# A change to a kernel

A Trainium2 kernel in raw Bass. Each change is traced through the code before it is run; then its result is given, and at the end why.

## The inputs

From the reference program:

~~~python
kernel_name = 'mk_conv_attn_hybrid_d4_conv_nchw512_r4_acbb0f'
~~~

The reference program's inputs, by name, type and shape:

~~~text
x: float32 [16, 128, 16, 16]
L0_conv_conv_w: float32 [32, 128, 1, 1]
L0_conv_conv_b: float32 [32]
L0_conv_conv_k_w: float32 [1, 2, 1, 1]
L0_conv_conv_k_b: float32 [1]
L0_conv_conv_k2_w: float32 [1, 2, 1, 1]
L0_conv_conv_k2_b: float32 [1]
L0_conv_conv_kernel_w: float32 [25, 1, 1, 1]
L0_conv_conv_kernel_b: float32 [25]
L0_conv_conv_kernel2_w: float32 [9, 1, 1, 1]
L0_conv_conv_kernel2_b: float32 [9]
L0_conv_adap_bias: float32 [32]
L0_conv_atrous_bias: float32 [32]
L0_conv_fuse_w: float32 [128, 64, 1, 1]
L0_conv_fuse_b: float32 [128]
L2_attn_Wq: float32 [128, 128]
L2_attn_bq: float32 [128]
L2_attn_Wk: float32 [128, 128]
L2_attn_bk: float32 [128]
L2_attn_Wv: float32 [128, 128]
L2_attn_bv: float32 [128]
L2_attn_Wo: float32 [128, 128]
L2_attn_bo: float32 [128]
L2_ffn_router_w: float32 [8, 128]
L2_ffn_w_gate: float32 [8, 128, 256]
L2_ffn_w_up: float32 [8, 128, 256]
L2_ffn_w_down: float32 [8, 256, 128]
L3_attn_Wq: float32 [128, 128]
L3_attn_Wkv: float32 [256, 128]
L3_ffn_Wg: float32 [128, 8]
L3_ffn_W: float32 [8, 128, 512]
L3_ffn_V: float32 [8, 128, 512]
L3_ffn_W2: float32 [8, 512, 128]
~~~

## The kernel

This version passes the check below. Parts that the changes do not touch are left out, as marked.

~~~python
from contextlib import ExitStack
import concourse.bass as bass
from concourse import mybir
F32 = mybir.dt.float32
F32R = mybir.dt.float32r
U32 = mybir.dt.uint32
I32 = mybir.dt.int32
ALU = mybir.AluOpType
ACT = mybir.ActivationFunctionType
AX_X = mybir.AxisListType.X
P = 128
N, C, H, W = 16, 128, 16, 16
PIX = H * W
TOK = N * PIX
# ... lines 15 to 45 left out
class Step:
    def __init__(self, i, c, width):
        self.i, self.c, self.width = i, c, width
    def __add__(self, d):
        return Step(self.i, self.c + d, self.width)
    @property
    def n(self):
        return self.width * self.i + self.c
    @property
    def round(self):
        return self.i + self.c // self.width
    @property
    def b(self):
        return self.c % 2
    @property
    def b4(self):
        return self.c % 4
    @property
    def reuses(self):
        return not (isinstance(self.i, int) and self.c < self.width)
def pipeline(eng, stages, items, width=4):
    lags = [lag for lag, _ in stages]
    start, end = max(lags) + width, items - 1 + min(lags)
    rounds = (end - start) // width
    def step(at, known=None):
        for lag, body in stages:
            item = None if known is None else known - lag
            if item is None or 0 <= item < items:
                body(at + -lag, item == 0, item == items - 1)
    for s in range(min(lags), start):
        step(Step(0, s, width), s)
    with eng.Fori(0, rounds) as i:
        for c in range(width):
# ... lines 79 to 84 stand in the diff
    Kit.used.clear()
    with nc.Block() as block:
        @block.gpsimd
        def _(pool):
            nc.gpsimd.sem_clear(range(numbers[0], numbers[-1] + 1))
def channel_means(nc, step, stats, out):
    step(nc.vector.tensor_tensor(out, stats[:, :, 1], stats[:, :, 4], ALU.add))
    return nc.vector.tensor_scalar(out, out, 0.5, None, ALU.mult)
def variances(nc, step, stats, tmp, out, count):
    step(nc.vector.tensor_tensor(tmp, stats[:, :, 1], stats[:, :, 4], ALU.subtract))
    step(nc.vector.scalar_tensor_tensor(tmp, tmp, 0.25, tmp, ALU.mult, ALU.mult))
    step(nc.vector.tensor_tensor(out, stats[:, :, 2], stats[:, :, 5], ALU.add))
    return nc.vector.scalar_tensor_tensor(out, out, 1.0 / count, tmp, ALU.mult, ALU.add)
def adaptive_conv(nc, top, x_dram, cw_dram, cb_dram, f1_dram, f2_dram, fuse_dram, ab_dram, fb_dram,
                  taps_dram, scal_dram):
    X, ps = top.X, top.ps
    with ExitStack() as ctx:
        k = Kit(nc, ctx)
        xn = top.T[:].rearrange("p t c -> p (t c)")
        cw = k.sb("cw", [P, P])
        cb = k.sb("cb", [P, 1])
        f1 = k.sb("f1", [P, P])
        f2 = k.sb("f2", [P, P])
        fuse = k.sb("fuse", [2 * CM, P])
        ab = k.sb("ab", [2 * CM, 1])
        fb = k.sb("fb", [P, 1])
        taps = k.sb("taps", [P, 4, TAP_TILES])
        scal = k.sb("scal", [P, 6])
        gavg = top.gavg
        stats = k.sb("stats", [P, N, 6])
# ... lines 115 to 145 left out
        def _(sp):
            for i in range(4):
                sp.dma_start(X[:, i * (TOK // 4):(i + 1) * (TOK // 4)],
                             x_dram[:, i * (TOK // 4):(i + 1) * (TOK // 4)]).then_inc(x_in[i], 16)
            for dst, src in ((cw, cw_dram), (cb, cb_dram), (f1, f1_dram), (f2, f2_dram), (fuse, fuse_dram),
                             (ab, ab_dram), (fb, fb_dram)):
                sp.dma_start(dst[:], src).then_inc(w_in, 16)
            sp.dma_start(taps[:], taps_dram).then_inc(taps_in, 16)
            sp.dma_start(scal[:], scal_dram.partition_broadcast(P)).then_inc(taps_in, 16)
# ... lines 155 to 170 left out
        def _(act):
# ... lines 172 to 175 left out
            def normed(pair):
# ... lines 177 to 181 left out
            def features(pair, b):
# ... lines 183 to 190 left out
            def lone_taps(pair):
                for a in range(2):
                    n = 2 * pair + a
                    act.wait_ge(wimg_used, n + 1)
                    for t in LONE:
                        last = nc.scalar.activation(wimg[:, a, t, :], f1[:], ACT.Copy,
                                                    scale=gk[:, 0, bass.ds(n, 1), t])
                    last.then_inc(lone_ready, 1)
            for pair in range(2):
                normed(pair)
# ... lines 201 to 203 left out
            with act.Fori(0, N // 4 - 1) as i:
                for b in range(2):
                    features(2 * i + b, b)
                    normed(2 * i + b + 2)
                    lone_taps(2 * i + b)
            for b in range(2):
                features(N // 2 - 2 + b, b)
                lone_taps(N // 2 - 2 + b)
        @block.tensor
        def _(pe):
# ... lines 214 to 223 left out
            def features(pair, b):
# ... lines 225 to 238 left out
            for b in range(2):
                features(b, b)
            keep_warm(nc, top, 3, 7, xn)
            with pe.Fori(0, N // 4 - 1) as i:
                for b in range(2):
# ... lines 244 to 247 left out
                    features(pair + 2, b)
# ... lines 249 to 254 left out
        def _(dve):
# ... lines 256 to 277 left out
            step(nc.vector.tensor_tensor(dev[:], mean_c[:], top.mean[:], ALU.subtract))
# ... lines 279 to 282 left out
            step(nc.vector.tensor_tensor(pooled[:], mean_c[:], top.mean[:], ALU.subtract))
# ... lines 284 to 341 left out
def box_conv(nc, top, load_next):
    X, T, ps = top.X, top.T, top.ps
    PH, PW = H + 2, W + 2
    with ExitStack() as ctx:
# ... lines 346 to 363 left out
        def _(sp):
            load_next(sp)
        @block.scalar
        def _(act):
# ... lines 368 to 371 left out
            def normed(at, first, last):
# ... lines 373 to 377 left out
            def tokens(at, first, last):
                act.wait_ge(tok_ps, at.n + 5)
                nc.scalar.activation(T[:, bass.ds(2 * at.n, 2), :].rearrange("p t c -> p (t c)"),
                                     ps[:, at.b4, 0:2 * P], ACT.Copy).then_inc(tok_ready, 1)
            pipeline(act, [(-2, normed), (1, tokens)], N)
        @block.gpsimd
        def _(pool):
# ... lines 385 to 390 left out
            pipeline(pool, [(0, middle)], N)
        @block.tensor
        def _(pe):
# ... lines 394 to 409 left out
            pipeline(pe, [(0, transpose)], N)
        @block.vector
        def _(dve):
# ... lines 413 to 419 left out
            step(nc.vector.tensor_tensor(dev[:], mean_c[:], top.mean[:], ALU.subtract))
# ... lines 421 to 434 left out
            def statistics(at, first, last):
                dve.wait_ge(tok_ready, at.n + 5)
                token_statistics(nc, top, at.n)
            pipeline(dve, [(0, row_sums), (3, statistics)], N)
def keep_warm(nc, top, products, bank, rhs=None):
    rhs = top.T[:].rearrange("p t c -> p (t c)") if rhs is None else rhs
    for _ in range(products):
# ... lines 442 to 447 left out
        step = Chain(dve, chain)
# ... lines 449 to 460 left out
def image_loop(eng, body):
    body(0, 0, True, False)
    with eng.Fori(0, (N - 2) // 2) as i:
        for b in (1, 2):
            body(2 * i + b, b % 2, False, False)
    body(N - 1, (N - 1) % 2, False, True)
class AttentionWeights:
    def __init__(self, k):
# ... lines 469 to 476 left out
        self.loaded = k.sem("attention_weights_in")
    def load(self, sp, wq, wk, wv, wo, bq, bk, bv, bo):
        for dst, src in ((self.wq, wq), (self.wk, wk)):
            sp.dma_start(dst[:].rearrange("p g c -> p (g c)"), src).then_inc(self.loaded, 16)
        for dst, src in ((self.wv, wv), (self.wo, wo), (self.bq, bq), (self.bk, bk), (self.bv, bv)):
            sp.dma_start(dst[:], src).then_inc(self.loaded, 16)
        for t in range(2):
            sp.dma_start(self.bo[:, t, :], bo.partition_broadcast(P)).then_inc(self.loaded, 16)
def softmax_attention(nc, top, weights):
# ... lines 486 to 490 left out
    with ExitStack() as ctx:
# ... lines 492 to 494 left out
        w_in = weights.loaded
# ... lines 496 to 538 left out
        def periods(eng, body):
            for n in range(2):
                body(n, n % 2, n)
            with eng.Fori(0, (N - 6) // 2) as i:
                for c in (2, 3):
                    body(2 * i + c, c % 2, None)
            for n in range(N - 4, N):
                body(n, n % 2, n)
# ... lines 547 to 551 left out
        def _(pool):
# ... lines 553 to 557 left out
            def splits(m, b, fresh=False):
# ... lines 559 to 565 left out
                nc.gpsimd.tensor_tensor(qa[:, b], q32[:, b], q_low[:], ALU.subtract).then_inc(qa_ready, 1)
# ... lines 567 to 571 left out
                nc.gpsimd.tensor_tensor(kl[:], k32[:, b], ka[:, b], ALU.subtract).then_inc(kl_ready, 1)
# ... lines 573 to 578 left out
            def normed(m, b):
                wait_apart(pool, xT_ps, m - 1, passed_pool)
                of_tile = lambda v: v[:, bass.ds(2 * m, 2)].unsqueeze(2).broadcast_to([P, 2, C])
                nc.gpsimd.tensor_tensor(xn[:, b], T[:, bass.ds(2 * m, 2), :], of_tile(top.ln_mean),
                                        ALU.subtract).then_inc(centred, 1)
# ... lines 584 to 587 left out
            normed(2, 0)
            def period(n, b, known):
                if image_exists(known, 3):
                    normed(n + 3, 1 - b)
# ... lines 592 to 595 left out
        def _(act):
# ... lines 597 to 601 left out
            def transposed(m, b):
                act.wait_ge(xT_ps, m + 1)
                nc.scalar.activation(xT[:, b, :], XT, ACT.Copy).then_inc(xT_ready, 1)
# ... lines 605 to 614 left out
            def values(m, b, first=False):
# ... lines 616 to 618 left out
                nc.scalar.activation(vaug[:, b, :, :, 1:1 + HD],
                                     V.rearrange("p (t h d) -> p t h d", t=2, d=HD), ACT.Copy).then_inc(v_ready, 1)
# ... lines 621 to 626 left out
            def unnormed(n):
                act.wait_ge(pv_ps, 2 * n + 2)
                nc.scalar.activation(heads_T[:], PV, ACT.Copy).then_inc(headsT_ready, 1)
# ... lines 630 to 822 left out
        def _(dve):
# ... lines 824 to 834 left out
            def normed(m, b):
                for t in range(2):
                    last = nc.vector.tensor_scalar(
                        xn[:, b, t, :], T[:, 2 * m + t, :],
                        top.ln_mean[:, 2 * m + t:2 * m + t + 1], top.ln_rstd[:, 2 * m + t:2 * m + t + 1],
                        ALU.subtract, ALU.mult)
# ... lines 841 to 851 left out
            def normalise(n):
# ... lines 853 to 859 left out
            def add_output(n):
                dve.wait_ge(out_ps, n + 1)
                dve.wait_ge(bo_added, n + 1)
                t = T[:, bass.ds(2 * n, 2), :].rearrange("p t c -> p (t c)")
                nc.vector.tensor_tensor(t, OUT, t, ALU.add).then_inc(tok_ready, 1)
            def statistics(n):
                dve.wait_ge(tok_ready, n + 1)
                token_statistics(nc, top, n)
            normed(0, 0)
            normed(1, 1)
# ... lines 870 to 874 left out
            def period(n, b, known):
# ... lines 876 to 881 left out
                if known != 0:
                    normalise(n - 1)
# ... lines 884 to 889 left out
                if known != 0:
                    add_output(n - 1)
                if image_exists(known, 1):
                    queries_low(n + 1, 1 - b, 0)
                if known != 0:
                    statistics(n - 1)
            periods(dve, period)
            normalise(N - 1)
            add_output(N - 1)
            statistics(N - 1)
def token_statistics(nc, top, n):
    for a in range(2):
        t = 2 * n + a
        last = nc.vector.bn_stats(top.ln_stats[:, bass.ds(t, 1), :].rearrange("p a s -> p (a s)"),
                                  top.T[:, bass.ds(t, 1), :].rearrange("p a c -> p (a c)"))
    return last
class Moe:
    E, TOP = 8, 2
    SLOT_TILES = (TOP * TOK + E * (P - 1)) // P
    def __init__(self, nc, k, hidden, tag):
        self.F = hidden
        self.tag = tag
        self.split = 2 * hidden > 512
        if self.split:
            self.w_high, self.w_low = (k.sb(f"{tag}_{s}", [P, self.E, 2 * hidden], F32R) for s in ("w_high", "w_low"))
        else:
            self.w_in = k.sb(f"{tag}_w_in", [P, self.E, 2 * hidden])
        self.w_out = k.sb(f"{tag}_w_out", [P, self.E, hidden // P, C])
        self.gather = k.sb(f"{tag}_gather", [P, self.SLOT_TILES], U32)
        self.scatter = k.sb(f"{tag}_scatter", [P, self.SLOT_TILES], U32)
        self.expert = k.sb(f"{tag}_expert", [P, self.SLOT_TILES], I32)
        self.weight = k.sb(f"{tag}_weight", [P, self.TOP, TILES])
        self.weights_in = k.sem(f"{tag}_weights_in")
        self.xn_dram = nc.dram_tensor(f"{tag}_normed", [TOK, C], F32, kind="Internal").ap()
        self.by_slot = not self.split
        if self.by_slot:
            self.slots = k.sb(f"{tag}_slots", [P, self.TOP, TILES], U32)
# ... lines 927 to 932 stand in the diff
        self.raw = k.sb("raw_weights", [P, 2, moe.F])
        self.loaded = [k.sem(f"raw_in{b}") for b in range(2)]
        self.high_ready, self.low_ready = k.sem("w_high_rd"), k.sem("w_low_rd")
    def piece(self, w, j):
        return w[:, j // 2, (j % 2) * self.moe.F:(j % 2 + 1) * self.moe.F]
    def load(self, sp, j):
# ... lines 939 to 950 stand in the diff
    EPS = 1e-6
    AW = C + NH
    with ExitStack() as ctx:
        k = Kit(nc, ctx)
        wq = k.sb("e_wq", [P, C])
        wkv = k.sb("e_wkv", [P, 2 * C])
        own = k.sb("e_own", [P, AW])
        xn = k.sb("e_xn", [P, 2, 2, C])
        xT = k.sb("e_xT", [P, 2, PIX])
        q_exp = k.sb("e_q_exp", [P, PIX])
        q_neg = k.sb("e_q_neg", [P, PIX])
        q = k.sb("e_q", [P, 2, PIX])
        k_exp = k.sb("e_k_exp", [P, 2, C])
        k_neg = k.sb("e_k_neg", [P, 2, C])
        kf = k.sb("e_k", [P, 2, 2, C])
        v = k.sb("e_v", [P, 2, 2, AW])
        kv = k.sb("e_kv", [P, 2, AW])
        inv = k.sb("e_inv", [P, 2, NH])
        heads = k.sb("e_heads", [P, 2, 2, C])
        w_in, chain, chain_pool, own_ready, ones_ready = (
            k.sem(f"e_{s}") for s in ("w_in", "chain", "chain_pool", "own_rd", "ones_rd"))
        xn_ready, xT_ps, xT_ready, q_ps, kv_ps, q_parts, kv_parts, qf_ready, kf_ready = (
            k.sem(f"e_{s}") for s in ("xn_rd", "xT_ps", "xT_rd", "q_ps", "kv_ps", "q_parts", "kv_parts",
                                      "qf_rd", "kf_rd"))
        shift = k.sb("e_shift", [P, 4, 2])
        rstd = k.sb("e_rstd", [P, 4, 2])
        stats = k.sb("e_stats", [P, 2, 6])
        mean_var = k.sb("e_mean_var", [P, 4, 2, 2])
        neg_mean = k.sb("e_neg_mean", [P, 4, 2])
        ys = k.sb("e_ys", [P, 4, 2, moe.TOP, C])
        ys_in = [k.sem(f"e_ys_in{b}") for b in range(4)]
        log_var = k.sb("e_log_var", [P, 2])
        log_ready = k.sem("e_log_rd")
        ys_read, first_added, stats_ready, aggregated, var_ready, rstd_ready, ln_ready = (
# ... lines 985 to 991 left out
        SUM = lambda b: ps[:, 4 * b + 2, 0:AW]
        OUT = lambda b: ps[:, 4 * b + 3, 0:2 * AW].rearrange("p (t c) -> p t c", t=2)
        block = ctx.enter_context(nc.Block())
        @block.sync
        def _(sp):
            sp.dma_start(wq[:], wq_dram).then_inc(w_in, 16)
            sp.dma_start(wkv[:], wkv_dram).then_inc(w_in, 16)
        @block.gpsimd
        def _(pool):
            step = Chain(pool, chain_pool)
            nc.gpsimd.memset(v[:, :, :, C:], 1.0).then_inc(ones_ready, 1)
            step(nc.gpsimd.memset(own[:], 1.0))
            for cols, within in ((own[:, 0:C].rearrange("p (h d) -> p h d", d=HD), [[0, HD]]), (own[:, C:], [])):
                step(nc.gpsimd.affine_select(out=cols, in_=cols, compare_op=ALU.is_ge, fill=0.0, base=0,
                                             pattern=[[-HD, NH]] + within, channel_multiplier=1))
                step(nc.gpsimd.affine_select(out=cols, in_=cols, compare_op=ALU.is_ge, fill=0.0, base=HD - 1,
                                             pattern=[[HD, NH]] + within, channel_multiplier=-1))
            nc.gpsimd.memset(top.pool_scratch[:], 0.0).then_inc(own_ready, 1)
            pool.sem_inc(tok_ready, 2)
            def gather(m, t):
                if m >= 4 and t == 0:
                    pool.wait_ge(ys_read, m - 3)
                for c in range(moe.TOP):
                    nc.gpsimd.indirect_dma_start(
                        ys[:, m % 4, t, c, :], None, moe.y_dram,
                        bass.IndirectOffsetOnAxis(ap=moe.slots[:, c, 2 * m + t:2 * m + t + 1],
                                                  axis=0)).then_inc(ys_in[m % 4], 16)
            def add_output(n):
                pool.wait_ge(heads_ready, n + 3)
                t = T[:, 2 * n:2 * n + 2, :]
                nc.gpsimd.tensor_tensor(t, t, heads[:, n % 2], ALU.add).then_inc(tok_ready, 1)
# ... lines 1023 to 1034 stand in the diff
            act.wait_ge(ones_ready, 1)
            act.sem_inc(q_parts, 2)
            act.sem_inc(kv_parts, 2)
            def norm_factors(at, first, last):
                act.wait_ge(var_ready, at.n + 1)
                nc.scalar.activation(log_var[:], mean_var[:, at.b4, :, 1], ACT.Ln, bias=top.eps5[:]).then_inc(log_ready, 1)
                act.wait_ge(log_ready, at.n + 1)
                nc.scalar.activation(rstd[:, at.b4, :], log_var[:], ACT.Exp, scale=-0.5).then_inc(rstd_ready, 1)
                act.wait_ge(rstd_ready, at.n + 1)
                for t in range(2):
                    ins = nc.scalar.activation(shift[:, at.b4, t:t + 1], neg_mean[:, at.b4, t:t + 1], ACT.Copy,
                                               scale=rstd[:, at.b4, t:t + 1])
                ins.then_inc(ln_ready, 1)
            def normed(at, first, last):
                act.wait_ge(ln_ready, at.n + 1)
                act.wait_ge(xT_ps, at.n + 1)
                for t in range(2):
                    ins = nc.scalar.activation(
                        xn[:, at.b, t, :], T[:, bass.ds(2 * at.n + t, 1), :].rearrange("p t c -> p (t c)"), ACT.Identity,
                        bias=shift[:, at.b4, t:t + 1], scale=rstd[:, at.b4, t:t + 1])
                ins.then_inc(xn_ready, 1)
            def transposed(at, first, last):
                act.wait_ge(xT_ps, at.n + 3)
                nc.scalar.activation(xT[:, at.b, :], XT(at.b), ACT.Copy).then_inc(xT_ready, 1)
            def parts(at, first, last):
                act.wait_ge(q_ps, at.n + 1)
                act.wait_ge(qf_ready, at.n + 2)
                nc.scalar.activation(q_neg[:], Q(at.b), ACT.Relu, scale=-1.0).then_inc(q_neg_ready, 1)
                act.wait_ge(kv_ps, at.n + 1)
                act.wait_ge(kf_ready, at.n + 2)
                nc.scalar.activation(k_neg[:], KV(at.b)[:, :, 0, :], ACT.Relu, scale=-1.0).then_inc(k_neg_ready, 1)
                act.wait_ge(q_neg_ready, at.n + 1)
                nc.scalar.activation(q_exp[:], q_neg[:], ACT.Exp, scale=-1.0).then_inc(q_parts, 1)
                act.wait_ge(sum_ps, at.n + 1)
# ... lines 1069 to 1075 stand in the diff
            pe.sem_inc(xT_ps, 2)
            pe.sem_inc(sum_ps, 2)
            pe.sem_inc(out_ps, 2)
            def transpose(at, first, last):
                pe.wait_ge(xn_ready, at.n + 1)
                pe.wait_ge(qf_ready, at.n + 1)
                for t in range(2):
                    ins = nc.tensor.transpose(XT(at.b)[:, t * P:(t + 1) * P], xn[:, at.b, t, :], ident[:])
                ins.then_inc(xT_ps, 1)
            def project(at, first, last):
                pe.wait_ge(xT_ready, at.n + 1)
                pe.wait_ge(kf_ready, at.n + 1)
                nc.tensor.matmul(Q(at.b), wq[:], xT[:, at.b, :], start=True, stop=True).then_inc(q_ps, 1)
                for t in range(2):
                    ins = nc.tensor.matmul(KV(at.b)[:, t].rearrange("p w c -> p (w c)"),
                                           xT[:, at.b, t * P:(t + 1) * P], wkv[:], start=True, stop=True)
                ins.then_inc(kv_ps, 1)
            def sum_tokens(at, first, last):
                pe.wait_ge(kf_ready, at.n + 3)
                pe.wait_ge(sum_ready, at.n + 1)
                for t in range(2):
                    ins = nc.tensor.matmul(SUM(at.b), kf[:, at.b, t, :], v[:, at.b, t, :], start=(t == 0), stop=(t == 1))
                ins.then_inc(sum_ps, 1)
            def output(at, first, last):
                pe.wait_ge(sum_ready, at.n + 3)
                pe.wait_ge(heads_ready, at.n + 1)
                for t in range(2):
                    ins = nc.tensor.matmul(OUT(at.b)[:, t, :], q[:, at.b, t * P:(t + 1) * P], kv[:, at.b, :],
                                           start=True, stop=True)
                ins.then_inc(out_ps, 1)
            pipeline(pe, [(-1, transpose), (0, project), (2, output), (1, sum_tokens)], N, 2)
        @block.vector
        def _(dve):
            dve.wait_ge(own_ready, 1)
            for s in (qf_ready, kf_ready, sum_ready, heads_ready):
                dve.sem_inc(s, 2)
            def moe_output(at, first, last):
                of_tile = lambda t: T[:, bass.ds(2 * at.n + t, 1), :].rearrange("p t c -> p (t c)")
                dve.wait_ge(ys_in[at.b4], 16 * 2 * moe.TOP * (at.round + 1))
                for c in range(moe.TOP):
                    for t in range(2):
                        ins = nc.vector.scalar_tensor_tensor(
                            of_tile(t), ys[:, at.b4, t, c, :], moe.weight[:, c, bass.ds(2 * at.n + t, 1)], of_tile(t),
                            ALU.mult, ALU.add)
                    ins.then_inc((first_added, ys_read)[c], 1)
                    dve.wait_ge((first_added, ys_read)[c], at.n + 1)
                for t in range(2):
# ... lines 1123 to 1128 stand in the diff
                dve.wait_ge(aggregated, at.n + 1)
                nc.vector.tensor_scalar(neg_mean[:, at.b4, :], mean_var[:, at.b4, :, 0], -1.0, None,
                                        ALU.mult).then_inc(var_ready, 1)
            def features(at, first, last):
                dve.wait_ge(q_parts, at.n + 3)
                dve.wait_ge(out_ps, at.n + 1)
                nc.vector.scalar_tensor_tensor(q[:, at.b, :], Q(at.b), 0.0, q_exp[:], ALU.max,
                                               ALU.add).then_inc(qf_ready, 1)
                dve.wait_ge(kv_parts, at.n + 3)
                nc.vector.scalar_tensor_tensor(kf[:, at.b], KV(at.b)[:, :, 0, :], 0.0, k_exp[:], ALU.max,
                                               ALU.add).then_inc(kf_ready, 1)
            def sums(at, first, last):
                dve.wait_ge(sum_ps, at.n + 3)
                dve.wait_ge(out_ps, at.n + 1)
                nc.vector.tensor_tensor(kv[:, at.b, :], SUM(at.b), own[:], ALU.mult).then_inc(sum_ready, 1)
            def normalise(at, first, last):
                dve.wait_ge(out_ps, at.n + 3)
                nc.vector.tensor_scalar(inv[:], OUT(at.b)[:, :, C:], EPS, None, ALU.add).then_inc(inv_ready, 1)
                dve.wait_ge(inv_ready, 2 * at.n + 1)
                nc.vector.reciprocal(inv[:], inv[:]).then_inc(inv_ready, 1)
                dve.wait_ge(inv_ready, 2 * at.n + 2)
                dve.wait_ge(tok_ready, at.n + 1)
                for t in range(2):
                    ins = nc.vector.tensor_tensor(
                        heads[:, at.b, t, :].rearrange("p (h d) -> p h d", d=HD),
                        OUT(at.b)[:, t, 0:C].rearrange("p (h d) -> p h d", d=HD),
                        inv[:, t, :].unsqueeze(2).broadcast_to([P, NH, HD]), ALU.mult)
                ins.then_inc(heads_ready, 1)
# ... lines 1157 to 1163 stand in the diff
    TABLE = SLOT_TILES + SLOT_TILES % 2
    GROUP = 4
    NEVER = 4.0 * TOK
    def group_loop(eng, body):
        groups = TILES // GROUP
        body(0, 0, True, False)
        with eng.Fori(0, (groups - 2) // 2) as i:
            for b in (1, 2):
                body(2 * i + b, b % 2, False, False)
        body(groups - 1, (groups - 1) % 2, False, True)
    tag = moe.tag
    with ExitStack() as ctx:
        k = Kit(nc, ctx)
        sb = lambda name, shape, dt=F32: k.sb(f"{tag}_{name}", shape, dt)
        sem = lambda *names: [k.sem(f"{tag}_{s}") for s in names]
        router = sb("router", [P, E])
        xn = top.X[:].rearrange("p (t c) -> p t c", c=C)
        xT = sb("xT", [P, 2, GROUP * P])
        logits = sb("logits", [P, TILES, E])
        rest = sb("rest", [P, TILES, E])
        same = sb("same", [P, TILES, E])
        chosen = sb("chosen", [P, 2, TILES, E])
        both = sb("both", [P, TILES, E])
        best = sb("best", [P, 2, TILES])
        rank = sb("rank", [P, TILES])
        ratio = sb("ratio", [P, TILES])
        scan = sb("scan", [P, 2, TILES, E])
        total = sb("total", [P, TILES, E])
        place = sb("place", [P, TILES, E])
        beyond = sb("beyond", [P, E, TILES])
# ... lines 1194 to 1200 left out
        passed = sb("passed", [P, SLOT_TILES, E])
        tile_expert = sb("tile_expert", [P, SLOT_TILES])
# ... lines 1203 to 1206 left out
        before = sb("before", [P, P])
# ... lines 1208 to 1211 left out
        found = sb("found", [P, 2, SLOT_TILES])
        token = sb("token", [P, SLOT_TILES])
        empty = sb("empty", [P, SLOT_TILES])
        target = sb("target", [P, SLOT_TILES])
# ... lines 1216 to 1227 left out
        def _(sp):
            sp.dma_start(router[:], router_dram).then_inc(router_in, 16)
            groups = moe.xn_dram.rearrange("(p g t) c -> g p t c", p=P, t=GROUP)
            for g in range(TILES // GROUP):
                sp.wait_ge(xn_ready, g + 1)
                sp.dma_start(groups[g], xn[:, g * GROUP:(g + 1) * GROUP, :]).then_inc(xn_stored, 16)
            if not moe.split:
                sp.dma_start(moe.w_in[:], w_in_dram).then_inc(moe.weights_in, 16)
            sp.dma_start(moe.w_out[:], w_out_dram).then_inc(moe.weights_in, 16)
            sp.wait_ge(xn_stored, 16 * (TILES // GROUP))
# ... lines 1238 to 1250 left out
        def _(act):
            norm_on_scalar(act)
            act.sem_inc(logit_ready, 2)
            def copy_group(g, b):
                act.wait_ge(xT_ps, g + 1)
                act.wait_ge(logit_ps, g + 1)
                nc.scalar.activation(xT[:, b, :], ps[:, b, :], ACT.Copy).then_inc(xT_ready, 1)
            def copy_logits(g, b):
                act.wait_ge(logit_ps, g + 3)
                nc.scalar.activation(logits[:, bass.ds(g * GROUP, GROUP), :].rearrange("p t e -> p (t e)"),
                                     ps[:, 2 + b, 0:GROUP * E], ACT.Copy).then_inc(logit_ready, 1)
# ... lines 1262 to 1272 left out
            def columns(g, b, first, last):
                act.wait_ge(tile_ready, g + 1)
                act.wait_ge(table_ps, g + 1)
                for t in range(GROUP):
                    ins = nc.scalar.activation(column[:, b, t], tile_hot[:, b, t], ACT.Copy,
# ... lines 1278 to 1323 left out
        def _(dve):
            step = Chain(dve, chain)
            norm_on_vector(dve)
            with dve.Fori(0, 2) as i:
                for t in range(TILES // 2):
                    tile = i * (TILES // 2) + t
                    ins = nc.vector.tensor_scalar(
                        xn[:, bass.ds(tile, 1), :].rearrange("p t c -> p (t c)"),
                        T[:, bass.ds(tile, 1), :].rearrange("p t c -> p (t c)"),
                        top.ln_mean[:, bass.ds(tile, 1)], top.ln_rstd[:, bass.ds(tile, 1)], ALU.subtract, ALU.mult)
# ... lines 1334 to 1348 left out
            nc.vector.tensor_tensor(rank[:], best[:, 1], best[:, 0], ALU.subtract).then_inc(gap_ready, 1)
# ... lines 1350 to 1362 left out
            sums, shift = used[:], 1
            for i in range(3):
                dst = ends[:, i % 2]
                nc.vector.tensor_copy(dst[:, 0:shift], sums[:, 0:shift])
                step(nc.vector.tensor_tensor(dst[:, shift:], sums[:, shift:], sums[:, 0:E - shift], ALU.add))
                sums, shift = dst, 2 * shift
            step(nc.vector.tensor_tensor(base[:], sums, used[:], ALU.subtract))
            step(nc.vector.tensor_tensor(place[:], src, total[:], ALU.subtract))
# ... lines 1371 to 1394 left out
            step(nc.vector.tensor_tensor(passed[:], up_to[:, 0:SLOT_TILES].unsqueeze(2).broadcast_to([P, SLOT_TILES, E]),
                                         sums.unsqueeze(1).broadcast_to([P, SLOT_TILES, E]), ALU.is_ge))
# ... lines 1397 to 1403 left out
            step(nc.vector.tensor_copy(found[:], FOUND[:, :, 0:SLOT_TILES]))
            step(nc.vector.tensor_tensor(token[:], found[:, 0], found[:, 1], ALU.add))
            nc.vector.tensor_scalar(moe.gather[:], token[:], 1.0, 0.0, ALU.subtract, ALU.max)
# ... lines 1407 to 1410 left out
def experts(nc, top, moe, split=None):
    ps, ident = top.ps, top.ident
    F, SLOT_TILES = moe.F, moe.SLOT_TILES
    CHUNKS = F // P
    tag = moe.tag
    with ExitStack() as ctx:
# ... lines 1417 to 1420 left out
        xgT = sb("xgT", [P, 2, P], F32R if moe.split else F32)
        xgT_low = sb("xgT_low", [P, 2, P], F32R)
        silu = sb("silu", [P, 2, F])
        h = sb("h", [P, 2, F])
        hT = sb("hT", [P, 2, F])
        y = sb("y", [P, 4, C])
        gathered, scattered = (sem(*(f"{s}{b}" for b in range(4))) for s in ("gathered", "scattered"))
        xg_ps, xg_ready, gu_ps, silu_ready, h_ready, h_ps, hT_ready, y_ps, y_ready = sem(
            "xg_ps", "xg_rd", "gu_ps", "silu_rd", "h_rd", "h_ps", "hT_rd", "y_ps", "y_rd")
        xg_copied = sem("xg_copied")[0]
        if not moe.split:
            xg_copied = xg_ready
        GATE = lambda b: ps[:, 2 * b, 0:F]
        UP = lambda b: ps[:, 2 * b + 1, 0:F] if moe.split else ps[:, 2 * b, F:2 * F]
        XT = lambda b: ps[:, 6, b * P:(b + 1) * P]
        HT = lambda b: ps[:, 4 + b, 0:F]
        Y = lambda b: ps[:, 7, b * C:(b + 1) * C]
        block = ctx.enter_context(nc.Block())
        @block.gpsimd
        def _(pool):
            def gather(n):
                pool.wait_ge(xg_ps, n + 1)
                nc.gpsimd.indirect_dma_start(
                    xg[:, n % 4, :], None, moe.xn_dram,
                    bass.IndirectOffsetOnAxis(ap=moe.gather[:, n:n + 1], axis=0)).then_inc(gathered[n % 4], 16)
            def scatter(n):
                pool.wait_ge(y_ready, n + 3)
                nc.gpsimd.indirect_dma_start(
                    moe.y_dram, bass.IndirectOffsetOnAxis(ap=moe.scatter[:, n:n + 1], axis=0),
                    y[:, n % 4, :], None, bounds_check=TOK * moe.TOP - 1,
                    oob_is_err=False).then_inc(scattered[n % 4], 16)
            for step in range(-3, SLOT_TILES + 2):
                if step + 3 < SLOT_TILES:
# ... lines 1454 to 1469 stand in the diff
        def _(pe):
            keep_warm(nc, top, 3, 7)
            pe.wait_ge(moe.weights_in, (1 if moe.split else 2) * 16)
            pe.sem_inc(xg_ps, 4)
            pe.sem_inc(h_ps, 2)
            pe.sem_inc(gu_ps, 2)
            pe.sem_inc(y_ps, 2)
            expert = [pe.alloc_register(f"{tag}_expert{b}") for b in range(4)]
            nc.disable_value_cache = True
            def expert_of(at):
                return bass.RuntimeValue.of_register_unchecked(expert[at.b4]).with_bounds(min_val=0, max_val=moe.E - 1)
            def load_expert(at, first, last):
                pe.reg_load(expert[at.b4], moe.expert[0:1, bass.ds(at.n, 1)])
            def transpose_x(at, first, last):
                pe.wait_ge(gathered[at.b4], 16 * (at.round + 1))
                pe.wait_ge(xg_ready, at.n + 1)
                nc.tensor.transpose(XT(at.b), xg[:, at.b4, :], ident[:]).then_inc(xg_ps, 1)
            def gate_up(at, first, last):
                pe.wait_ge(xg_ready, at.n + 2)
                pe.wait_ge(h_ready, at.n + 1)
                of_expert = lambda w: w[:, bass.ds(expert_of(at), 1), :].rearrange("p e f -> p (e f)")
                if not moe.split:
                    ins = nc.tensor.matmul(ps[:, 2 * at.b, 0:2 * F], xgT[:, at.b, :], of_expert(moe.w_in),
                                           start=True, stop=True)
                else:
                    passes = ((xgT, moe.w_high), (xgT, moe.w_low), (xgT_low, moe.w_high))
                    for i, (x, w) in enumerate(passes):
                        for o, cols in ((GATE(at.b), slice(0, F)), (UP(at.b), slice(F, 2 * F))):
                            ins = nc.tensor.matmul(o, x[:, at.b, :], of_expert(w)[:, cols],
                                                   start=(i == 0), stop=(i == len(passes) - 1))
                ins.then_inc(gu_ps, 1)
            def transpose_h(at, first, last):
                pe.wait_ge(h_ready, at.n + 3)
                pe.wait_ge(hT_ready, at.n + 1)
                for c in range(CHUNKS):
                    ins = nc.tensor.transpose(HT(at.b)[:, c * P:(c + 1) * P], h[:, at.b, c * P:(c + 1) * P], ident[:])
                ins.then_inc(h_ps, 1)
            def down(at, first, last):
                pe.wait_ge(hT_ready, at.n + 3)
                pe.wait_ge(y_ready, at.n + 2)
                for c in range(CHUNKS):
                    ins = nc.tensor.matmul(Y(at.b), hT[:, at.b, c * P:(c + 1) * P],
                                           moe.w_out[:, bass.ds(expert_of(at), 1), c, :].rearrange("p e c -> p (e c)"),
                                           start=(c == 0), stop=(c == CHUNKS - 1))
                ins.then_inc(y_ps, 1)
            pipeline(pe, [(0, gate_up), (-1, load_expert), (-1, transpose_x), (1, transpose_h), (2, down)], SLOT_TILES)
            nc.disable_value_cache = False
        @block.scalar
        def _(act):
            if not moe.split:
                act.sem_inc(xg_ready, 1)
            act.sem_inc(hT_ready, 2)
            def gate(at, first, last):
                act.wait_ge(gu_ps, at.n + 3)
                act.wait_ge(h_ready, at.n + 1)
                nc.scalar.activation(silu[:, at.b, :], GATE(at.b), ACT.Silu).then_inc(silu_ready, 1)
            def copy_x(at, first, last):
                act.wait_ge(xg_ps, at.n + 5)
                nc.scalar.activation(xgT[:, at.b, :], XT(at.b), ACT.Copy).then_inc(xg_copied, 1)
            def copy_h(at, first, last):
# ... lines 1530 to 1536 stand in the diff
            dve.sem_inc(y_ready, 2)
            def hidden(at, first, last):
                dve.wait_ge(silu_ready, at.n + 1)
                dve.wait_ge(h_ps, at.n + 1)
                nc.vector.tensor_tensor(h[:, at.b, :], UP(at.b), silu[:, at.b, :], ALU.mult).then_inc(h_ready, 1)
            def result(at, first, last):
                dve.wait_ge(y_ps, at.n + 3)
                if at.reuses:
                    dve.wait_ge(scattered[at.b4], 16 * at.round)
                nc.vector.tensor_copy(y[:, at.b4, :], Y(at.b)).then_inc(y_ready, 1)
            def low_x(at, first, last):
                dve.wait_ge(xg_copied, at.n + 1)
                dve.wait_ge(gu_ps, at.n + 1)
                nc.vector.tensor_tensor(xgT_low[:, at.b, :], XT(at.b), xgT[:, at.b, :],
                                        ALU.subtract).then_inc(xg_ready, 1)
            low = []
# ... lines 1553 to 1559 stand in the diff
        k = Kit(nc, ctx)
        tag = moe.tag
        PARTS = 8
        STEP = TILES // PARTS
        ys = k.sb(f"{tag}_ys", [P, TILES, moe.TOP, C])
        ys_in = [k.sem(f"{tag}_ys_in{i}") for i in range(PARTS)]
        scaled, first_added, added, stored = (
            k.sem(f"{tag}_{s}") for s in ("scaled", "first_added", "added", "stored"))
        block = ctx.enter_context(nc.Block())
        @block.sync
        def _(sp):
            parts = moe.y_dram.rearrange("(p i t c) d -> i p t c d", t=STEP, p=P, c=moe.TOP)
            for i in range(PARTS):
                sp.dma_start(ys[:, i * STEP:(i + 1) * STEP], parts[i]).then_inc(ys_in[i], 16)
            if out is not None:
                out_parts = out.rearrange("(i t p) c -> i p t c", t=STEP, p=P)
                for i in range(PARTS):
                    sp.wait_ge(added, i + 1)
                    sp.dma_start(out_parts[i], T[:, i * STEP:(i + 1) * STEP, :]).then_inc(stored, 16)
                sp.wait_ge(stored, 16 * PARTS)
        @block.scalar
        def _(act):
            for i in range(PARTS):
                act.wait_ge(ys_in[i], 16)
                for t in range(i * STEP, (i + 1) * STEP):
                    ins = nc.scalar.activation(ys[:, t, 1], ys[:, t, 1], ACT.Copy, scale=moe.weight[:, 1, t:t + 1])
                ins.then_inc(scaled, 1)
        @block.gpsimd
        def _(pool):
            for i in range(PARTS):
                tiles = slice(i * STEP, (i + 1) * STEP)
# ... lines 1591 to 1594 left out
        def _(dve):
            def statistics(i):
# ... lines 1597 to 1599 left out
            for i in range(PARTS):
# ... lines 1601 to 1605 left out
                if out is None and i > 0:
                    statistics(i - 1)
            if out is None:
                statistics(PARTS - 1)
# ... lines 1610 to 1625 left out
def layouts(i):
    import numpy as np
    i = {k: np.asarray(v) for k, v in i.items()}
# ... lines 1629 to 1674 left out
    def expert_weights(gate, up, down):
        e, f, c = down.shape
        return (np.concatenate([gate, up], axis=2).transpose(1, 0, 2),
# ... lines 1678 to 1682 left out
    return {k: np.ascontiguousarray(v) for k, v in out.items()}
def program(nc, d, out):
    Kit.used.clear()
    with ExitStack() as ctx:
        top = Top(nc, ctx)
        adaptive_conv(nc, top, *[d[n] for n in ("x", "cw", "cb", "f1", "f2", "fuse", "ab", "fb", "taps", "scal")])
        with ExitStack() as attention:
            weights = AttentionWeights(Kit(nc, attention))
            box_conv(nc, top, lambda sp: weights.load(
                sp, *[d[n] for n in ("wq", "wk", "wv", "wo", "bq", "bk", "bv", "bo")]))
# ... lines 1693 to 1705 left out
def kernel(**inputs):
# ... lines 1707 to 1710 left out
    drams = {name: nc.dram_tensor(f"in_{name}", a.shape, mybir.dt.from_np(a.dtype), kind="ExternalInput").ap()
             for name, a in laid_out.items()}
    out = nc.dram_tensor("out_tokens", (TOK, C), F32, kind="ExternalOutput").ap()
    program(nc, drams, out)
    r = _run(nc, [{f"in_{name}": a for name, a in laid_out.items()}], core_ids=[0])
    tokens = r.results[0]["out_tokens"]
    return tokens.reshape(N, PIX, C).transpose(0, 2, 1).reshape(N, C, H, W)
~~~

## The check

Each version is built for the chip and then run in the instruction-level simulator with its race detector on. The run must end, and the outputs must be finite and agree with the reference within bounds. A version can fail by a data race, a semaphore race, a deadlock, NaN or inf, wrong values, a read of memory that it has not written, or a refusal by the build. The simulator fills memory that was never written with NaN and refuses most reads of bytes that still belong to an earlier tile. The race detector takes semaphore waits and drains, with what follows from them, as order. Queue order serves between TensorE's matmuls and transposes, except in the row-tile case below; on another engine it does not order a compute instruction's write after an earlier compute instruction's read, whatever the distance. It also counts as data races, when nothing orders them, two engines on one PSUM bank and 32-partition quadrant, reads included; two matmuls from different row tiles of one tiling mode into one bank and quadrant; and two Pool instructions in which different Q7 cores both read or both write the same 16 partitions, the cores being counted from each operand's start partition. A wait on an engine's compute instruction covers its earlier compute instructions. Most reads of SBUF or PSUM bytes last written under another tensor's name are refused, padding included.

## Change 1, to the kernel above

~~~diff
--- before.py
+++ after.py
@@ -79,6 +79,12 @@
             step(Step(i, start + c, width))
     for s in range(start + width * rounds, items + max(lags)):
         step(Step(0, s, width), s)
+def written_out(stages, items):
+    lags = [lag for lag, _ in stages]
+    for s in range(min(lags), items + max(lags)):
+        for lag, body in stages:
+            if 0 <= s - lag < items:
+                body(Step(0, s - lag, 4), s == lag, s - lag == items - 1)
 def clear_semaphores(nc):
     numbers = sorted(s.num for s in Kit.used)
     assert numbers[-1] - numbers[0] + 1 == len(numbers)
@@ -927,6 +933,7 @@
         rows = self.SLOT_TILES * P if self.by_slot else TOK * self.TOP
         self.y_dram = nc.dram_tensor(f"{tag}_results", [rows, C], F32, kind="Internal").ap()
 class WeightSplit:
+    EVERY = 4
     def __init__(self, nc, k, moe, w_in_dram):
         self.nc, self.moe, self.dram = nc, moe, w_in_dram
         self.pieces = 2 * moe.E
@@ -939,12 +946,22 @@
         if j >= 2:
             sp.wait_ge(self.low_ready, j - 1)
         sp.dma_start(self.raw[:, j % 2, :], self.piece(self.dram, j)).then_inc(self.loaded[j % 2], 16)
-    def divide(self, pool, j):
-        raw, high = self.raw[:, j % 2, :], self.piece(self.moe.w_high, j)
-        pool.wait_ge(self.loaded[j % 2], 16 * (j // 2 + 1))
-        self.nc.gpsimd.tensor_copy(high, raw).then_inc(self.high_ready, 1)
-        pool.wait_ge(self.high_ready, j + 1)
-        self.nc.gpsimd.tensor_tensor(self.piece(self.moe.w_low, j), raw, high, ALU.subtract).then_inc(self.low_ready, 1)
+    def high(self, act):
+        def body(at, first, last):
+            j = at.n // self.EVERY
+            if at.n % self.EVERY == 0 and j < self.pieces:
+                act.wait_ge(self.loaded[j % 2], 16 * (j // 2 + 1))
+                self.nc.scalar.activation(self.piece(self.moe.w_high, j), self.raw[:, j % 2, :],
+                                          ACT.Copy).then_inc(self.high_ready, 1)
+        return body
+    def low(self, dve):
+        def body(at, first, last):
+            j = at.n // self.EVERY
+            if at.n % self.EVERY == 2 and j < self.pieces:
+                dve.wait_ge(self.high_ready, j + 1)
+                self.nc.vector.tensor_tensor(self.piece(self.moe.w_low, j), self.raw[:, j % 2, :],
+                                             self.piece(self.moe.w_high, j), ALU.subtract).then_inc(self.low_ready, 1)
+        return body
 def linear_attention(nc, top, wq_dram, wkv_dram, moe):
     T, ps, ident = top.T, top.ps, top.ident
     NH, HD = 8, 16
@@ -1023,12 +1040,12 @@
             for m in range(2):
                 for t in range(2):
                     gather(m, t)
-            for m in range(N + 5):
+            for m in range(N + 6):
                 if m + 2 < N:
                     for t in range(2):
                         gather(m + 2, t)
-                if m >= 5:
-                    add_output(m - 5)
+                if m >= 6:
+                    add_output(m - 6)
         @block.scalar
         def _(act):
             nc.scalar.preload_act_table_set("natural_log_exp_and_others")
@@ -1069,7 +1086,7 @@
                 nc.scalar.activation(v[:, at.b, :, 0:C], KV(at.b)[:, :, 1, :], ACT.Copy)
                 act.wait_ge(k_neg_ready, at.n + 1)
                 nc.scalar.activation(k_exp[:], k_neg[:], ACT.Exp, scale=-1.0).then_inc(kv_parts, 1)
-            pipeline(act, [(-1, transposed), (0, parts), (-3, norm_factors), (-2, normed)], N, 4)
+            pipeline(act, [(-1, transposed), (-3, norm_factors), (-2, normed), (0, parts)], N, 4)
         @block.tensor
         def _(pe):
             pe.wait_ge(w_in, 2 * 16)
@@ -1123,6 +1140,8 @@
                     ins = nc.vector.bn_stats(stats[:, t, :], of_tile(t))
                 ins.then_inc(stats_ready, 1)
                 dve.wait_ge(stats_ready, at.n + 1)
+                if at.reuses:
+                    dve.wait_ge(ln_ready, (at + -4).n + 1)
                 for t in range(2):
                     ins = nc.vector.bn_aggr(mean_var[:, at.b4, t, :], stats[:, t, :])
                 ins.then_inc(aggregated, 1)
@@ -1157,7 +1176,7 @@
             def statistics(at, first, last):
                 dve.wait_ge(tok_ready, at.n + 3)
                 token_statistics(nc, top, at.n)
-            pipeline(dve, [(2, normalise), (0, features), (1, sums), (-3, moe_output), (3, statistics)], N, 4)
+            pipeline(dve, [(-4, moe_output), (2, normalise), (0, features), (1, sums), (3, statistics)], N, 4)
 def route(nc, top, moe, router_dram, w_in_dram, w_out_dram):
     T, ps, ident = top.T, top.ps, top.ident
     E, SLOT_TILES = moe.E, moe.SLOT_TILES
@@ -1454,16 +1473,19 @@
                     gather(step + 3)
                 if step >= 2 and not moe.by_slot:
                     scatter(step - 2)
-                if split and step >= 2 and step % 4 == 2 and step // 4 < split.pieces:
-                    split.divide(pool, step // 4)
             for b in range(4):
                 pool.wait_ge(scattered[b], 16 * ((SLOT_TILES - b + 3) // 4))
         if moe.by_slot:
             @block.sync
             def _(sp):
+                if split:
+                    split.load(sp, 0)
+                    split.load(sp, 1)
                 for n in range(SLOT_TILES):
-                    if split and n % 4 == 0 and n // 4 < split.pieces:
-                        split.load(sp, n // 4)
+                    if split and n % 4 == 3:
+                        j = n // 4 + 2
+                        if j < split.pieces:
+                            split.load(sp, j)
                     sp.wait_ge(y_ready, n + 3)
                     sp.dma_start(moe.y_dram[n * P:(n + 1) * P, :], y[:, n % 4, :]).then_inc(scattered[n % 4], 16)
         @block.tensor
@@ -1530,7 +1552,11 @@
                 act.wait_ge(h_ps, at.n + 3)
                 act.wait_ge(y_ps, at.n + 1)
                 nc.scalar.activation(hT[:, at.b, :], HT(at.b), ACT.Copy).then_inc(hT_ready, 1)
-            pipeline(act, [(0, gate), (-1, copy_x), (1, copy_h)], SLOT_TILES)
+            stages = [(0, gate), (-1, copy_x), (1, copy_h)]
+            if split:
+                written_out(stages + [(0, split.high(act))], SLOT_TILES)
+            else:
+                pipeline(act, stages, SLOT_TILES)
         @block.vector
         def _(dve):
             dve.sem_inc(h_ready, 2)
@@ -1553,7 +1579,11 @@
             if moe.split:
                 dve.sem_inc(xg_ready, 1)
                 low = [(-1, low_x)]
-            pipeline(dve, low + [(0, hidden), (2, result)], SLOT_TILES)
+            stages = low + [(0, hidden), (2, result)]
+            if split:
+                written_out(stages + [(0, split.low(dve))], SLOT_TILES)
+            else:
+                pipeline(dve, stages, SLOT_TILES)
 def combine(nc, top, moe, out):
     T = top.T
     with ExitStack() as ctx:
~~~

### Trace

1. The hunks, in order.
 - New `written_out`: runs the stages with Python integers, `Step(0, s - lag, 4)`.
 - `WeightSplit`: `EVERY = 4`; `divide` on Pool becomes `high` on ScalarE and `low` on VectorE. Touches `raw`, `w_high`, `w_low`, `loaded`, `high_ready`, `low_ready`.
 - Linear attention, Pool: `add_output(m - 5)` becomes `add_output(m - 6)`, loop to N + 6.
 - ScalarE order: transposed, norm_factors, normed, parts (lags unchanged).
 - `moe_output`: a wait on `ln_ready` before `bn_aggr`.
 - VectorE: `moe_output` moves from lag -3 to -4 and to first place.
 - `experts`: Pool loses `divide`; SP loads pieces 0 and 1 first, then piece n//4 + 2 at n%4 == 3; ScalarE and VectorE use `written_out` when `split` is given.

2. `written_out` indices. Step(0, n, 4) gives n = 4*0 + n, round = n//4, b4 = n%4, and `reuses` is true for n >= 4. For result(4) the wait is `scattered[0] >= 16`, one store; for n = 70 it is scattered[2] >= 272, 17 stores (2, 6, ..., 66). SLOT_TILES = (8192 + 1016)//128 = 71. ScalarE lags -1..1 run s = -1..71 and VectorE lags 0..2 run s = 0..72, so every item runs once.

3. Coverage of the pieces. There are 2 * 8 = 16. high(j) is at item 4j (last 60), low(j) at 4j + 2 (last 62), both below 71. Loads: n = 3 gives j = 2, n = 7 gives 3, n = 55 gives 15, n = 59 gives 16 and is refused by `if j < split.pieces`. All 16 are loaded and divided.

4. Can SP, ScalarE and VectorE wait in a ring? SP at n = 3 runs load(2): `low_ready >= 1`, low(0) at VectorE step 2, after high(0) at ScalarE step 0, whose piece was loaded up front. VectorE step 2 also needs result(0), which needs no store. In general load at n waits for low(n//4) at VectorE step n - 1 (n%4 == 3); the result in that step is n - 3, needing store n - 7, already issued. In the other direction, high(j) at ScalarE step 4j needs load(j) at SP n = 4j - 5, which needs y_ready for result(4j - 6), at VectorE step 4j - 4. That needs ScalarE only through step 4j - 4 or so. Middle trip j = 8: load at n = 27, result(26) at step 28, high at step 32. Last: j = 15, n = 55, result(54) at step 56, high at 60. No ring.

5. Is `raw` overwritten early? load(j) waits `low_ready >= j - 1`, so low(j-2) is complete. It waited `high_ready >= j - 1`, so ScalarE's high(j-2) is complete too. Both readers precede the DMA. For the semaphore, load(j+2) raises `loaded[j % 2]` only after low(j), which follows ScalarE's wait for 16*(j//2 + 1); only load(j)'s 16 increments can meet that wait. Each of `high_ready` and `low_ready` has one incrementing engine.

6. Operand legality and values. high is an ACT.Copy from F32 SBUF into F32R; `copy_x` writes F32R `xgT` the same way when `moe.split`. low is a VectorE subtraction with an F32R second input and F32R output, as in `low_x`. The arithmetic, high = rounded raw and low = raw - high, is kept. Both SBUF inputs span partitions from 0, so they share a start quadrant. Copy sits in every table set as filler, by the Trainium skill's ScalarE page, so Silu stays valid alongside it. No PSUM is touched. `w_high` piece j is written before low reads it, under its own name. The readers in the later experts block come after the end of this block, where the Pool writes also ended.

7. Pool without `divide`: it keeps gathers and the final `scattered` waits. SP still issues 71 stores; for b = 0 the wait is 16 * (71 - 0 + 3)//4 stores = 18, matching items 0, 4, ..., 68. The removed waits on `loaded` and `high_ready` now sit in high and low.

8. VectorE pipeline with lag -4: start = 3 + 4 = 7, end = 15 - 4 = 11, rounds = 1. Prologue s = -4..6, loop s = 7..10, tail s = 11..18. In the loop moe_output handles 11..14 and statistics 4..7, all valid; the tail's s = 11 takes moe_output(15). In the loop c = 11..14, b4 = c%4, round = i + c//4: item 11 waits `ys_in[3] >= 64 * 3`, three gathers of four DMAs. Right.

9. Does the new wait deadlock? moe_output(s+4) at VectorE step s waits `ln_ready >= s + 1`, norm_factors(s), at ScalarE step s - 3. Before that in ScalarE's queue are transposed(s-2) and parts(s-4). transposed(s-2) needs transpose(s-2), which needs `qf_ready >= s - 1`: two preset, so features(s-4), VectorE step s - 4. parts(s-4) needs features(s-5) and project(s-4). PE's output(s-6) needs sums(s-6) at step s - 5 and normalise(s-8). norm_factors(s) needs moe_output(s), step s - 4. All are before step s. First use: item 4 at s = 0 needs norm_factors(0) at ScalarE step -3, fed by moe_output(0) at s = -4.

10. The reordered ScalarE step s: normed(s+2) now precedes parts(s). It needs `ln_ready >= s + 3`, from norm_factors(s+2) a step earlier, and `xT_ps >= s + 3`, transpose(s), at PE step s - 1, which needs features(s-2). norm_factors(s+3) needs moe_output(s+3), VectorE step s - 1. So features(s), waiting on parts(s), is not needed by anything ahead of parts(s). No ring.

11. Pool's shift. normalise(s-2) waits `tok_ready >= s - 1`, add_output(s-4), now at m = s + 2 after gather(s+4), which waits `ys_read >= s + 1`, moe_output(s) at step s - 4. add_output(s-4) waits heads of normalise(s-4), step s - 2. statistics(s-3) needs add_output(s-3) at m = s + 3, behind gather(s+5), whose wait is moe_output(s+1), step s - 3. And moe_output(s+4) needs gather(s+4), behind add_output(s-5), needing normalise(s-5) at step s - 3. All earlier. The last is m = 21, add_output(15).

12. Does moe_output running one step earlier overwrite buffers? `ys` is held by `ys_read`. `mean_var` and `neg_mean` have four slots: item n reuses those of n - 4, read by norm_factors(n-4); `ln_ready >= n - 3` covers its Ln and both shift copies. VectorE's own read of mean_var(n-4) precedes `var_ready`, which precedes that `ln_ready`. `stats` is single, and the prior bn_aggr is covered by the `aggregated` wait. `shift` and `rstd`: norm_factors(n) follows transposed(n-2), hence normed(n-2), on ScalarE by way of xn_ready and xT_ps.

13. `inv` is single, so does moving moe_output lose an order between normalise(n-1)'s read and normalise(n)'s write? normalise(n) waits `out_ps >= n + 3`, output(n), which waits `sum_ready >= n + 3`, sums(n). VectorE issues sums(n) in step n + 1 after normalise(n-1), and a wait on it covers the earlier instructions. This holds in the tail too, once moe_output has ended.

14. PSUM under the new order. The definitions of XT, Q and KV are left out, so their banks are not read here. The guards keep their lines: transpose waits features(n-2), project waits transposed(n) and features(n-2), features waits parts(n). ScalarE's `transposed` and `parts` keep their relative order.
 `xT[b]`: transposed(s+1) follows parts(s-1), which waited project(s-1). `xn[b]`: normed waits the transpose of n - 2.

15. Weighing. No ring, early overwrite or wrong count was found. The riskiest new access is the DMA refill of `raw` while two engines read it, closed by `sp.wait_ge(self.low_ready, j - 1)` through low's wait on `high_ready`; next is bn_aggr into a reused `mean_var` slot, closed by the new `ln_ready` wait. Hidden lines leave a small risk. The forecast is a pass.

Verdict before the run: it passes the check (chance of passing: 88 in 100).

### Result

The version passed the check. It also gave the right result on a Trainium2 chip.

## Why change 1 passed

A near version failed with a data race:

~~~text
RaceCondition: Single-core race (core 0)
WRITE(e_mean_var) without proper synchronization with prior op READ(e_mean_var) which is Activation instruction #684, but this WRITE is only synchronized with Activation instructions through #683.
Prior Instruction I-7320 : ACT Activation wait:S[e_var_rd]>=1 out=[dt.float32@e_log_var_set:[[2, 128], [1, 2]]] in=[dt.float32@e_mean_var_set+1:[[16, 128], [2, 2]], dt.float32@eps5_set:[[1, 128], [1, 1]], 1, 0] func=ActivationFunctionType.Ln  update:S[e_log_rd]++1
Current Instruction I-7940 : DVE BNStatsAggregate wait:S[e_stats_rd]>=5 out=[dt.float32@e_mean_var_set:[[16, 128], [1, 2]]] in=[dt.float32@e_stats_set:[[12, 128], [1, 6]]] 
~~~

From that version to this one:

~~~diff
--- before.py
+++ after.py
@@ -1141,4 +1141,6 @@
                 ins.then_inc(stats_ready, 1)
                 dve.wait_ge(stats_ready, at.n + 1)
+                if at.reuses:
+                    dve.wait_ge(ln_ready, (at + -4).n + 1)
                 for t in range(2):
                     ins = nc.vector.bn_aggr(mean_var[:, at.b4, t, :], stats[:, t, :])
~~~

The place most easily broken is the reuse of `mean_var[:, at.b4]`, which has four slots. Item 4 writes slot 0 again, and `norm_factors(0)` reads that slot in its Ln.

In the kernel before the change, `moe_output` had lag -3 and stood after `features`. Item 4 therefore ran in step 1, after `features(0)` and `features(1)`, whose `dve.wait_ge(q_parts, at.n + 3)` covered ScalarE's earlier instructions, `norm_factors(0)` among them.

With lag -4 and first place, `moe_output(4)` runs at step 0, before any `features`. Later items still follow `features(n - 5)`, which waits on `parts(n - 5)`, queued after `norm_factors(n - 4)`. Item 4 alone has no such cover.

The near version's message fits exactly: the write is the bn_aggr with `wait:S[e_stats_rd]>=5` (item 4), and the prior read is the Ln with `wait:S[e_var_rd]>=1` (item 0).

The added `dve.wait_ge(ln_ready, (at + -4).n + 1)` becomes `ln_ready >= 1` for item 4. That increment sits on the last shift activation of `norm_factors(0)`, after the Ln. The deciding rule is the check's: a wait on an engine's compute instruction covers its earlier compute instructions. For item 4 the wait closes no ring, since `norm_factors(0)` needs only `moe_output(0)` and, ahead of it in ScalarE's queue, `ones_ready` from Pool's first memset; step 9 of the trace covers the later items.

The trace in hindsight. Step 12 decided it, with "`ln_ready >= n - 3` covers its Ln and both shift copies"; step 9 showed that the wait closes no ring and gave item 4 at s = 0 as its first use. Step 12 did not note that item 4 is the one item that needs the wait. Step 6 rested on left-out lines for the order of the two experts blocks, and step 14 for the definitions of XT, Q and KV. The pass settles both doubts for the simulator, and the chip run gave the right result.

To carry over. When a producer stage is moved earlier in a software pipeline, check the first item that reuses a buffer slot: the prologue may lack the later stage whose wait used to cover the old reader.
